# A change to a kernel

A Trainium2 kernel in raw Bass. Each change is traced through the code before it is run; then its result is given, and at the end why.

## The inputs

From the reference program:

~~~python
kernel_name = 'mk_adj_resnorm_d1_adj_r2_fb9445'
_drawn_inputs = setup_inputs
def setup_inputs(seed: int=0):
    np.random.seed(seed)
    _w = jnp.asarray
    def _rec_inputs():
        import jax
        import jax.numpy as jnp
        _gk = jax.random.key(seed)
        x = -9.806e-05 + 1 * jax.random.normal(jax.random.fold_in(_gk, 1), (4096, 64), jnp.float32)
        _w = (1.0 + jnp.arange(4096, dtype=jnp.float32)) ** (-0.5)
        _w = _w / _w.mean()
        _pij = jnp.clip(0.000488281 * _w[:, None] * _w[None, :], 0.0, 1.0)
        _a = jax.random.uniform(jax.random.fold_in(_gk, 2), (4096, 4096)) < _pij
        adj = _a.astype(jnp.int32)
        return (x, adj)
    x, adj = _rec_inputs()
    def _L0_gnn_setup():
        import jax, jax.numpy as jnp
        import numpy as np
        ALPHA = 0.2
        NEG_BIG = -9000000000000000.0
        key = jax.random.key(seed)
        k1, k2, k3, k4, k5 = jax.random.split(key, 5)
        N, M, F_in, F_out = (4096, 4096, 64, 64)
        item_embs = jax.random.normal(k1, (N, F_in), dtype=jnp.float32)
        entity_embs = jax.random.normal(k2, (M, F_in), dtype=jnp.float32)
        adj = jax.random.randint(k3, (N, M), 0, 2, dtype=jnp.int32)
        W = jax.random.normal(k4, (F_in, F_out), dtype=jnp.float32)
        a = jax.random.normal(k5, (2 * F_out, 1), dtype=jnp.float32)
        return {'item_embs': item_embs, 'entity_embs': entity_embs, 'adj': adj, 'W': W, 'a': a}
    _L0_gnn_all = _L0_gnn_setup()
    _L0_gnn_in = {k: v for k, v in _L0_gnn_all.items() if k in ('entity_embs', 'W', 'a')}
    del _L0_gnn_all
    return {'x': x, 'adj': adj, 'L0_gnn_entity_embs': _L0_gnn_in['entity_embs'], 'L0_gnn_W': _L0_gnn_in['W'], 'L0_gnn_a': _L0_gnn_in['a']}
def setup_inputs(seed=0):
    import zlib
    import numpy as np
    out = dict(_drawn_inputs(seed))
    spreads = {}
    factors = {}
    for name, (base, spread) in spreads.items():
        noise = np.random.default_rng([zlib.crc32(name.encode()), seed]).standard_normal(out[name].shape)
        drawn = base * np.exp(spread * noise) if base else spread * noise
        out[name] = jnp.asarray(drawn.astype(out[name].dtype))
    for name, factor in factors.items():
        out[name] = (out[name] * factor).astype(out[name].dtype)
    return out
~~~

## The kernel

This version passes the check below.

~~~python
import numpy as np
import concourse.bass as bass
from concourse import mybir
from contextlib import ExitStack
P = 128
N, M, F = 4096, 4096, 64
T = 8
SR = T * P
NG = N // SR
NT = N // P
NB = M // P
NP = NB // 2
H = M // 2
PH = 2 * NG
HB = NB // 2
V = 4
RING = 3 * T + T // 2
AHEAD = 4
FA = F + 1
ALPHA = 0.2
BIG = 8192.0
EPS = 1e-5
def attention_layernorm(nc, x, adj, ent, xT, entT, wT, aT, out):
    fp32, bf16, i32 = mybir.dt.float32, mybir.dt.bfloat16, mybir.dt.int32
    ALU, ACT, AX = mybir.AluOpType, mybir.ActivationFunctionType, mybir.AxisListType
    adj_t = adj.rearrange("(g p t) m -> g t p m", g=NG, p=P)
    x_g = x.rearrange("(g p t) f -> g p t f", g=NG, p=P)
    out_g = out.rearrange("(g p t) f -> g p t f", g=NG, p=P)
    ctx = ExitStack()
    with ctx:
        def sb(name, shape, dt):
            return ctx.enter_context(nc.sbuf_tensor(name, shape, dt))
        def sem(name):
            return ctx.enter_context(nc.semaphore(name))
        mask = sb("mask", [P, RING, H], bf16)
        qn = sb("qn", [P, M], bf16)
        found = sb("found", [P, H], bf16)
        pb = sb("pb", [P, N], fp32)
        ent_sb = sb("ent_sb", [P, NB, FA], fp32)
        x_sb = sb("x_sb", [P, T, F], fp32)
        leaky = sb("leaky", [P, 2, 2 * SR], fp32)
        wts = sb("wts", [P, 2, 2 * SR], fp32)
        diag = sb("diag", [P, 2, T, P], bf16)
        ident = sb("ident", [P, P], bf16)
        wT_sb = sb("wT_sb", [F, F], fp32)
        aT_sb = sb("aT_sb", [F, 2], fp32)
        wa = sb("wa", [F, 2], fp32)
        wa1_rep = sb("wa1_rep", [F, P], fp32)
        wa2_rep = sb("wa2_rep", [F, P], fp32)
        onesf = sb("onesf", [P, P], fp32)
        zrow = sb("zrow", [1, T // 2 * FA], bf16)
        qcol = sb("qcol", [P, NB], fp32)
        q_hi = sb("q_hi", [P, NB], fp32)
        q_lo = sb("q_lo", [P, NB], fp32)
        pcol = sb("pcol", [P, NT], fp32)
        qm = sb("qm", [P, 2], fp32)
        qg = sb("qg", [P, 2], fp32)
        qrange = sb("qrange", [P, 1], fp32)
        qinv = sb("qinv", [P, 1], fp32)
        qoff = sb("qoff", [P, 1], fp32)
        qmin = sb("qmin", [P, 1], fp32)
        top = sb("top", [P, 2, NT], fp32)
        empty = sb("empty", [P, NT], fp32)
        st = sb("st", [P, 4, T], fp32)
        ent_sum = sb("ent_sum", [P, FA], fp32)
        h = sb("h", [P, T, FA], fp32)
        e = sb("e", [P, T, F], fp32)
        y = sb("y", [P, T, F], fp32)
        rinv = sb("rinv", [P, T], fp32)
        mean = sb("mean", [P, T], fp32)
        var = sb("var", [P, T], fp32)
        rstd = sb("rstd", [P, T], fp32)
        mhalf = sb("mhalf", [P, T], fp32)
        y_out = sb("y_out", [P, T, F], fp32)
        turned = mask[0:F, 2 * T:3 * T, :].rearrange("p t m -> p (t m)").bitcast(fp32)
        xT_sb, entT_sb = turned[:, 0:N], turned[:, N:N + M]
        X = [ctx.enter_context(nc.psum_tensor(f"X{i}", [P, SR], fp32)) for i in range(2)]
        acc = [ctx.enter_context(nc.psum_tensor(f"acc{i}", [P, 512], fp32)) for i in range(2)]
        S = [ctx.enter_context(nc.psum_tensor(f"S{i}", [P, 512], fp32)) for i in range(2)]
        w_in = sem("w_in")
        xT_in = sem("xT_in")
        entT_in = sem("entT_in")
        ent_in = sem("ent_in")
        adj_in = [sem(f"adj_in{i}") for i in range(AHEAD)]
        x_in = sem("x_in")
        out_done = sem("out_done")
        ident_done = sem("ident_done")
        const_done = sem("const_done")
        wa_mm = sem("wa_mm")
        wa_done = sem("wa_done")
        cols_mm = sem("cols_mm")
        cols_done = sem("cols_done")
        qmax_done = sem("qmax_done")
        q_all = sem("q_all")
        q_step = sem("q_step")
        q_parts = sem("q_parts")
        rep_done = sem("rep_done")
        row_mm = sem("row_mm")
        q_rows = sem("q_rows")
        p_rows = sem("p_rows")
        sum_mm = sem("sum_mm")
        sum_done = sem("sum_done")
        top_done = sem("top_done")
        mask_done = sem("mask_done")
        st_step = sem("st_step")
        diag_done = sem("diag_done")
        x_done = sem("x_done")
        leaky_done = sem("leaky_done")
        z_done = sem("z_done")
        w_done = sem("w_done")
        w_used = sem("w_used")
        acc_free = sem("acc_free")
        ep_step = sem("ep_step")
        neg_done = sem("neg_done")
        exp_done = sem("exp_done")
        var_done = sem("var_done")
        rstd_done = sem("rstd_done")
        y_done = sem("y_done")
        block = ctx.enter_context(nc.Block())
        qneg = top[:, 0, 0:NB]
        def steps(eng, f, body, head=None):
            body(f, 0)
            if head:
                head()
            with eng.Fori(1, V) as v:
                body(f, v)
        def store(sp, g):
            sp.wait_ge(y_done, g + 1)
            sp.dma_start(out_g[g], y_out[:, :, :]).then_inc(out_done, 16)
            if g + 1 < NG:
                sp.dma_start(x_sb[:, :, :], x_g[g + 1]).then_inc(x_in, 16)
        def all_max(pool):
            pool.wait_ge(qmax_done, 2)
            pool.partition_all_reduce(qg[:, :], qm[:, :], P, bass.bass_isa.ReduceOp.max).then_inc(q_all, 1)
        def inverse_std(pool, g):
            pool.wait_ge(var_done, g + 1)
            pool.tensor_tensor(rstd[:, :], var[:, :], mhalf[:, :], ALU.pow).then_inc(rstd_done, 1)
        def elu_exp(act, g):
            act.wait_ge(neg_done, g + 1)
            act.activation(e[:, :, :], e[:, :, :], ACT.Exp).then_inc(exp_done, 1)
        @block.sync
        def _(sp):
            sp.dma_start(wT_sb[:, :], wT).then_inc(w_in, 16)
            sp.dma_start(aT_sb[:, :], aT).then_inc(w_in, 16)
            sp.dma_start(entT_sb, entT).then_inc(entT_in, 16)
            sp.dma_start(xT_sb, xT).then_inc(xT_in, 16)
            sp.dma_start(ent_sb[:, :, 0:F], ent.rearrange("(b p) f -> p b f", p=P)).then_inc(ent_in, 16)
            sp.dma_start(x_sb[:, :, :], x_g[0]).then_inc(x_in, 16)
            for g in range(NG):
                store(sp, g)
            sp.wait_ge(out_done, 16 * NG)
        @block.gpsimd
        def _(pool):
            pool.memset(ident[:, :], 0.0).then_inc(ident_done, 1)
            pool.wait_ge(ident_done, 1)
            pool.affine_select(out=ident[:, :], in_=ident[:, :], compare_op=ALU.not_equal, fill=1.0,
                               base=0, pattern=[[-1, P]], channel_multiplier=1).then_inc(ident_done, 1)
            def load(n):
                f, t = n // T, n % T
                if f == 2 and t == 0:
                    pool.wait_ge(cols_mm, 2)
                if n >= RING and (n - RING) % T == 0:
                    pool.wait_ge(x_done, HB * ((n - RING) // T + 1))
                col = H * (f % 2)
                pool.dma_start(mask[:, n % RING, :], adj_t[f // 2, t, :, col:col + H]).then_inc(adj_in[n % AHEAD], 16)
            for n in range(AHEAD):
                load(n)
            all_max(pool)
            for n in range(PH * T):
                f, t = n // T, n % T
                pool.wait_ge(adj_in[n % AHEAD], 16 * (n // AHEAD + 1))
                part = mask[:, n % RING, :]
                pool.tensor_scalar(part, part, 1.0, 0.0, ALU.min, ALU.max).then_inc(mask_done, 1)
                if n + AHEAD < PH * T:
                    load(n + AHEAD)
                if f >= 4 and f % 2 == 0 and t == T - 1:
                    inverse_std(pool, f // 2 - 2)
            for g in range(NG - 2, NG):
                inverse_std(pool, g)
        @block.scalar
        def _(act):
            for c in range(8):
                act.wait_ge(row_mm, 9 + c)
                act.activation(pb[:, 512 * c:512 * c + 512], S[c % 2][:, :], ACT.Copy).then_inc(p_rows, 1)
            act.wait_ge(p_rows, 8)
            act.wait_ge(q_parts, 1)
            def weights(slot, block):
                for b in range(2):
                    part = wts[:, slot, SR * b:SR * b + SR]
                    act.activation(part, part, ACT.Exp, bias=q_lo[:, bass.ds(block + b, 1)]).then_inc(w_done, 1)
            def scores(f, v):
                for c in range(2):
                    k = HB // 2 * f + 2 * v + c
                    if not (f == 0 and isinstance(v, int)):
                        act.wait_ge(z_done, 2 * k - 2)
                        weights(c, (HB * (f % 2) - 4 + NB) % NB + 2 * c if isinstance(v, int)
                                else HB * (f % 2) + 4 * v + 2 * c - 4)
                    for b in range(2):
                        act.activation(leaky[:, c, SR * b:SR * b + SR], pb[:, SR * (f // 2):SR * (f // 2) + SR],
                                       ACT.Relu, bias=q_hi[:, bass.ds(HB * (f % 2) + 4 * v + 2 * c + b, 1)],
                                       scale=1 - ALPHA).then_inc(leaky_done, 1)
            for f in range(PH):
                steps(act, f, scores)
                if f % 2 == 0 and f >= 2:
                    elu_exp(act, f // 2 - 1)
            for k in range(NP * NG - 2, NP * NG):
                act.wait_ge(z_done, 2 * k + 2)
                weights(k % 2, 2 * (k % NP))
            elu_exp(act, NG - 1)
        @block.vector
        def _(dve):
            dve.memset(onesf[:, :], 1.0)
            dve.memset(zrow[:, :], 0.0)
            dve.memset(mhalf[:, :], -0.5)
            dve.memset(ent_sb[:, :, F:FA], 1.0).then_inc(const_done, 1)
            dve.wait_ge(wa_mm, 1)
            dve.tensor_copy(wa[:, :], S[0][0:F, 0:2]).then_inc(wa_done, 1)
            dve.wait_ge(cols_mm, 1)
            dve.tensor_copy(qcol[:, :], S[1][:, 0:NB]).then_inc(cols_done, 1)
            dve.wait_ge(cols_done, 1)
            dve.tensor_reduce(qm[:, 0:1], qcol[:, :], AX.X, ALU.max).then_inc(qmax_done, 1)
            dve.tensor_scalar(q_hi[:, :], qcol[:, :], 1 - ALPHA, None, ALU.mult)
            dve.tensor_scalar(q_lo[:, :], qcol[:, :], ALPHA, None, ALU.mult).then_inc(q_parts, 1)
            dve.tensor_scalar(qneg, qcol[:, :], -1.0, None, ALU.mult).then_inc(q_step, 1)
            dve.wait_ge(q_step, 1)
            dve.tensor_reduce(qm[:, 1:2], qneg, AX.X, ALU.max).then_inc(qmax_done, 1)
            dve.wait_ge(q_all, 1)
            dve.tensor_scalar(qmin[:, :], qg[:, 1:2], -1.0, None, ALU.mult)
            dve.scalar_tensor_tensor(qrange[:, :], qg[:, 0:1], 1e-3, qg[:, 1:2], ALU.add, ALU.add).then_inc(q_step, 1)
            dve.wait_ge(q_step, 2)
            dve.tensor_scalar(qrange[:, :], qrange[:, :], 1.02, None, ALU.mult).then_inc(q_step, 1)
            dve.wait_ge(q_step, 3)
            dve.reciprocal(qinv[:, :], qrange[:, :]).then_inc(q_step, 1)
            dve.wait_ge(q_step, 4)
            dve.tensor_tensor(qoff[:, :], qg[:, 1:2], qinv[:, :], ALU.mult).then_inc(q_step, 1)
            dve.tensor_scalar(wa2_rep[:, :], onesf[0:F, :], wa[:, 1:2], qinv[0:F, :], ALU.mult,
                              ALU.mult).then_inc(rep_done, 1)
            dve.tensor_scalar(wa1_rep[:, :], onesf[0:F, :], wa[:, 0:1], None, ALU.mult).then_inc(rep_done, 1)
            dve.wait_ge(q_step, 5)
            for c in range(8):
                dve.wait_ge(row_mm, 1 + c)
                dve.tensor_scalar(qn[:, 512 * c:512 * c + 512], S[c % 2][:, :], qoff[:, :], 2.0 ** -7, ALU.add,
                                  ALU.max).then_inc(q_rows, 1)
            dve.wait_ge(q_rows, 8)
            def search(f, t):
                dve.wait_ge(mask_done, T * f + t + 1)
                if T * f + t:
                    dve.wait_ge(top_done, T * f + t)
                dve.tensor_tensor_reduce(out=found[:, :], in0=mask[:, (T * f + t) % RING, :], in1=qn[:, H * (f % 2):H * (f % 2) + H],
                                         scale=1.0, scalar=0.0, op0=ALU.mult, op1=ALU.max,
                                         accum_out=top[:, f % 2, T * (f // 2) + t:T * (f // 2) + t + 1]).then_inc(top_done, 1)
            def make_diag(g):
                s = slice(T * g, T * g + T)
                n = 6 * g
                dve.wait_ge(top_done, 2 * T * (g + 1))
                dve.tensor_tensor(st[:, 3], top[:, 0, s], top[:, 1, s], ALU.max).then_inc(st_step, 1)
                dve.wait_ge(st_step, n + 1)
                dve.tensor_scalar(empty[:, s], st[:, 3], 0.0, None, ALU.is_le)
                dve.tensor_scalar(st[:, 0], st[:, 3], qrange[:, :], qmin[:, :], ALU.mult, ALU.add).then_inc(st_step, 1)
                dve.wait_ge(st_step, n + 2)
                dve.tensor_tensor(st[:, 1], st[:, 0], pcol[:, s], ALU.add).then_inc(st_step, 1)
                dve.wait_ge(st_step, n + 3)
                dve.tensor_scalar(st[:, 2], st[:, 1], 0.0, 1 - ALPHA, ALU.max, ALU.mult).then_inc(st_step, 1)
                dve.wait_ge(st_step, n + 4)
                dve.scalar_tensor_tensor(st[:, 2], st[:, 0], ALPHA, st[:, 2], ALU.mult, ALU.add).then_inc(st_step, 1)
                dve.wait_ge(st_step, n + 5)
                dve.tensor_scalar(st[:, 3], st[:, 2], -1.0, BIG, ALU.mult, ALU.add).then_inc(st_step, 1)
                dve.wait_ge(st_step, n + 6)
                dve.tensor_tensor(diag[:, g % 2], ident[:, :].unsqueeze(1).to_broadcast([P, T, P]),
                                  st[:, 3].unsqueeze(2).to_broadcast([P, T, P]), ALU.mult).then_inc(diag_done, 1)
            def exponents(k):
                for b in range(2):
                    if k >= 2:
                        dve.wait_ge(w_used, 2 * k - 3 + b)
                    dve.wait_ge(x_done, 2 * k + b + 1)
                    dve.wait_ge(leaky_done, 2 * k + b + 1)
                    dve.scalar_tensor_tensor(wts[:, k % 2, SR * b:SR * b + SR], X[b][:, :], -BIG,
                                             leaky[:, k % 2, SR * b:SR * b + SR], ALU.add, ALU.add).then_inc(z_done, 1)
            def phase(f):
                for t in range(T):
                    if f + 2 < PH:
                        search(f + 2, t)
                        if f % 2 == 1 and t == T - 1:
                            make_diag(f // 2 + 1)
                    if f % 2 == 0 and f >= 2 and t == 2:
                        take_sums(f // 2 - 1)
                    exponents(HB // 2 * f + t)
                    if f % 2 == 0 and f >= 2 and t == 2:
                        attend(f // 2 - 1)
                if f % 2 == 0 and f >= 2:
                    finish(f // 2 - 1)
            def take_sums(g):
                dve.wait_ge(w_used, NB * g + NB)
                for t in range(T):
                    ins = dve.scalar_tensor_tensor(h[:, t, :], ent_sum[:, :], empty[:, T * g + t:T * g + t + 1],
                                                   acc[t // (T // 2)][:, FA * (t % (T // 2)):FA * (t % (T // 2)) + FA],
                                                   ALU.mult, ALU.add)
                ins.then_inc(acc_free, 1)
            chained = [0]
            def chain(ins):
                chained[0] += 1
                ins.then_inc(ep_step, 1)
                dve.wait_ge(ep_step, chained[0])
            def spread(a):
                return a[:, :].unsqueeze(2).to_broadcast([P, T, F])
            def attend(g):
                dve.wait_ge(acc_free, g + 1)
                dve.wait_ge(x_in, 16 * (g + 1))
                chain(dve.reciprocal(rinv[:, :], h[:, :, F]))
                chain(dve.tensor_tensor(y[:, :, :], h[:, :, 0:F], spread(rinv), ALU.mult))
                chain(dve.tensor_tensor(y[:, :, :], y[:, :, :], x_sb[:, :, :], ALU.add))
                dve.tensor_scalar(e[:, :, :], y[:, :, :], 0.0, None, ALU.min).then_inc(neg_done, 1)
                chain(dve.scalar_tensor_tensor(y[:, :, :], y[:, :, :], 0.0, x_sb[:, :, :], ALU.max, ALU.add))
            def finish(g):
                dve.wait_ge(exp_done, g + 1)
                chain(dve.scalar_tensor_tensor(y[:, :, :], e[:, :, :], -1.0, y[:, :, :], ALU.add, ALU.add))
                chain(dve.tensor_reduce(mean[:, :], y[:, :, :], AX.X, ALU.add))
                chain(dve.tensor_scalar(mean[:, :], mean[:, :], 1.0 / F, None, ALU.mult))
                chain(dve.tensor_tensor(y[:, :, :], y[:, :, :], spread(mean), ALU.subtract))
                chain(dve.tensor_tensor(e[:, :, :], y[:, :, :], y[:, :, :], ALU.mult))
                chain(dve.tensor_reduce(var[:, :], e[:, :, :], AX.X, ALU.add))
                dve.tensor_scalar(var[:, :], var[:, :], 1.0 / F, EPS, ALU.mult, ALU.add).then_inc(var_done, 1)
                dve.wait_ge(rstd_done, g + 1)
                if g >= 1:
                    dve.wait_ge(out_done, 16 * g)
                dve.tensor_tensor(y_out[:, :, :], y[:, :, :], spread(rstd), ALU.mult).then_inc(y_done, 1)
            for f in range(2):
                for t in range(T):
                    search(f, t)
            dve.wait_ge(cols_mm, 2)
            dve.tensor_copy(pcol[:, :], S[1][:, NB:NB + NT]).then_inc(cols_done, 1)
            dve.wait_ge(sum_mm, 1)
            dve.tensor_copy(ent_sum[:, :], S[0][:, 0:FA]).then_inc(sum_done, 1)
            dve.wait_ge(cols_done, 2)
            dve.wait_ge(sum_done, 1)
            make_diag(0)
            for f in range(PH):
                phase(f)
            take_sums(NG - 1)
            attend(NG - 1)
            finish(NG - 1)
        @block.tensor
        def _(pe):
            pe.wait_ge(w_in, 32)
            pe.matmul(S[0][0:F, 0:2], wT_sb[:, :], aT_sb[:, :], start=True, stop=True).then_inc(wa_mm, 1)
            pe.wait_ge(wa_done, 1)
            pe.wait_ge(entT_in, 16)
            for b in range(NB):
                ins = pe.matmul(S[1][:, b:b + 1], entT_sb[:, P * b:P * b + P], wa[:, 1:2], start=True, stop=True)
            ins.then_inc(cols_mm, 1)
            pe.wait_ge(rep_done, 1)
            pe.wait_ge(cols_done, 1)
            for c in range(8):
                if c >= 2:
                    pe.wait_ge(q_rows, c - 1)
                pe.matmul(S[c % 2][:, :], wa2_rep[:, :], entT_sb[:, 512 * c:512 * c + 512],
                          start=True, stop=True).then_inc(row_mm, 1)
            pe.wait_ge(rep_done, 2)
            pe.wait_ge(xT_in, 16)
            for c in range(8):
                if c < 2:
                    pe.wait_ge(q_rows, 7 + c)
                else:
                    pe.wait_ge(p_rows, c - 1)
                pe.matmul(S[c % 2][:, :], wa1_rep[:, :], xT_sb[:, 512 * c:512 * c + 512],
                          start=True, stop=True).then_inc(row_mm, 1)
            pe.wait_ge(p_rows, 8)
            for t in range(NT):
                ins = pe.matmul(S[1][:, NB + t:NB + t + 1], xT_sb[:, P * t:P * t + P], wa[:, 0:1], start=True, stop=True)
            ins.then_inc(cols_mm, 1)
            pe.wait_ge(ent_in, 16)
            pe.wait_ge(const_done, 1)
            for b in range(NB):
                ins = pe.matmul(S[0][:, 0:FA], onesf[:, :], ent_sb[:, b, :], start=(b == 0), stop=(b == NB - 1))
            ins.then_inc(sum_mm, 1)
            pe.wait_ge(ident_done, 2)
            def turn(f, v, c, b):
                for t in range(T):
                    ins = pe.matmul(X[b][:, P * t:P * t + P], mask[:, (T * f + t) % RING, bass.ds((4 * v + 2 * c + b) * P, P)],
                                    diag[:, f // 2 % 2, t, :], start=True, stop=True)
                ins.then_inc(x_done, 1)
            def weigh(block, slot, b):
                for t in range(T):
                    ins = pe.matmul(acc[t // (T // 2)][:, FA * (t % (T // 2)):FA * (t % (T // 2)) + FA],
                                    wts[:, slot, SR * b + P * t:SR * b + P * t + P],
                                    ent_sb[:, block + b, :], start=False, stop=True, skip_group_check=True)
                ins.then_inc(w_used, 1)
            def step(f, v):
                head = isinstance(v, int)
                for c in range(2):
                    k = HB // 2 * f + 2 * v + c
                    for b in range(2):
                        if not (head and k == 0):
                            pe.wait_ge(z_done, 2 * k + b - 1)
                        turn(f, v, c, b)
                        if not (head and f == 0):
                            pe.wait_ge(w_done, 2 * k - 3 + b)
                            weigh((HB * (f % 2) - 4 + NB) % NB + 2 * c if head else HB * (f % 2) + 4 * v + 2 * c - 4,
                                  c, b)
            def clear_acc(g):
                if g >= 1:
                    pe.wait_ge(acc_free, g)
                for a in acc:
                    pe.matmul(a[:, 0:T // 2 * FA], zrow[0:1, 0:P], zrow[0:1, :], start=True, stop=True)
            for f in range(PH):
                if f % 2 == 0:
                    pe.wait_ge(diag_done, f // 2 + 1)
                steps(pe, f, step, head=(lambda: clear_acc(f // 2)) if f % 2 == 0 else None)
            for c in range(2):
                for b in range(2):
                    pe.wait_ge(w_done, NB * NG - 3 + 2 * c + b)
                    weigh(NB - 4 + 2 * c, c, b)
def kernel(x, adj, L0_gnn_entity_embs, L0_gnn_W, L0_gnn_a):
    import concourse.bacc as bacc
    from concourse.bass_utils import run_bass_kernel_spmd
    x, adj, ent = np.asarray(x), np.asarray(adj), np.asarray(L0_gnn_entity_embs)
    w, a = np.asarray(L0_gnn_W), np.asarray(L0_gnn_a)
    xT = x.reshape(NG, P, T, F).transpose(3, 0, 2, 1).reshape(F, N)
    arrays = {"x": x, "adj": adj, "ent": ent, "xT": xT, "entT": ent.T, "wT": w.T, "aT": a.reshape(2, F).T}
    arrays = {k: np.ascontiguousarray(v) for k, v in arrays.items()}
    nc = bacc.Bacc("TRN2", target_bir_lowering=False, num_devices=1)
    args = {k: nc.dram_tensor(f"{k}_dram", v.shape, mybir.dt.from_np(v.dtype), kind="ExternalInput").ap()
            for k, v in arrays.items()}
    out = nc.dram_tensor("out_dram", (N, F), mybir.dt.float32, kind="ExternalOutput").ap()
    attention_layernorm(nc, **args, out=out)
    r = run_bass_kernel_spmd(nc, [{f"{k}_dram": v for k, v in arrays.items()}], core_ids=[0])
    return r.results[0]["out_dram"]
~~~

## The check

Each version is built for the chip and then run in the instruction-level simulator with its race detector on. The run must end, and the outputs must be finite and agree with the reference within bounds. A version can fail by a data race, a semaphore race, a deadlock, NaN or inf, wrong values, a read of memory that it has not written, or a refusal by the build. The simulator fills memory that was never written with NaN and refuses most reads of bytes that still belong to an earlier tile.

## Change 1, to the kernel above

~~~diff
--- before.py
+++ after.py
@@ -48,7 +48,8 @@
         wa1_rep = sb("wa1_rep", [F, P], fp32)
         wa2_rep = sb("wa2_rep", [F, P], fp32)
         onesf = sb("onesf", [P, P], fp32)
-        zrow = sb("zrow", [1, T // 2 * FA], bf16)
+        identf = sb("identf", [P, P], fp32)
+        acc_sb = sb("acc_sb", [FA, SR], fp32)
         qcol = sb("qcol", [P, NB], fp32)
         q_hi = sb("q_hi", [P, NB], fp32)
         q_lo = sb("q_lo", [P, NB], fp32)
@@ -75,7 +76,7 @@
         turned = mask[0:F, 2 * T:3 * T, :].rearrange("p t m -> p (t m)").bitcast(fp32)
         xT_sb, entT_sb = turned[:, 0:N], turned[:, N:N + M]
         X = [ctx.enter_context(nc.psum_tensor(f"X{i}", [P, SR], fp32)) for i in range(2)]
-        acc = [ctx.enter_context(nc.psum_tensor(f"acc{i}", [P, 512], fp32)) for i in range(2)]
+        acc = [ctx.enter_context(nc.psum_tensor(f"acc{i}", [FA, 512], fp32)) for i in range(2)]
         S = [ctx.enter_context(nc.psum_tensor(f"S{i}", [P, 512], fp32)) for i in range(2)]
         w_in = sem("w_in")
         xT_in = sem("xT_in")
@@ -110,6 +111,8 @@
         w_done = sem("w_done")
         w_used = sem("w_used")
         acc_free = sem("acc_free")
+        sums_done = sem("sums_done")
+        sums_free = sem("sums_free")
         ep_step = sem("ep_step")
         neg_done = sem("neg_done")
         exp_done = sem("exp_done")
@@ -152,7 +155,10 @@
         @block.gpsimd
         def _(pool):
             pool.memset(ident[:, :], 0.0).then_inc(ident_done, 1)
-            pool.wait_ge(ident_done, 1)
+            pool.memset(identf[:, :], 0.0).then_inc(ident_done, 1)
+            pool.wait_ge(ident_done, 2)
+            pool.affine_select(out=identf[:, :], in_=identf[:, :], compare_op=ALU.not_equal, fill=1.0,
+                               base=0, pattern=[[-1, P]], channel_multiplier=1).then_inc(ident_done, 1)
             pool.affine_select(out=ident[:, :], in_=ident[:, :], compare_op=ALU.not_equal, fill=1.0,
                                base=0, pattern=[[-1, P]], channel_multiplier=1).then_inc(ident_done, 1)
             def load(n):
@@ -161,20 +167,17 @@
                     pool.wait_ge(cols_mm, 2)
                 if n >= RING and (n - RING) % T == 0:
                     pool.wait_ge(x_done, HB * ((n - RING) // T + 1))
+                if n >= AHEAD:
+                    pool.wait_ge(mask_done, n - AHEAD + 1)
                 col = H * (f % 2)
                 pool.dma_start(mask[:, n % RING, :], adj_t[f // 2, t, :, col:col + H]).then_inc(adj_in[n % AHEAD], 16)
             for n in range(AHEAD):
                 load(n)
             all_max(pool)
-            for n in range(PH * T):
-                f, t = n // T, n % T
-                pool.wait_ge(adj_in[n % AHEAD], 16 * (n // AHEAD + 1))
-                part = mask[:, n % RING, :]
-                pool.tensor_scalar(part, part, 1.0, 0.0, ALU.min, ALU.max).then_inc(mask_done, 1)
-                if n + AHEAD < PH * T:
-                    load(n + AHEAD)
-                if f >= 4 and f % 2 == 0 and t == T - 1:
-                    inverse_std(pool, f // 2 - 2)
+            for n in range(AHEAD, PH * T):
+                load(n)
+                if n % (2 * T) == T - 1 and n > 4 * T:
+                    inverse_std(pool, n // (2 * T) - 2)
             for g in range(NG - 2, NG):
                 inverse_std(pool, g)
         @block.scalar
@@ -210,7 +213,6 @@
         @block.vector
         def _(dve):
             dve.memset(onesf[:, :], 1.0)
-            dve.memset(zrow[:, :], 0.0)
             dve.memset(mhalf[:, :], -0.5)
             dve.memset(ent_sb[:, :, F:FA], 1.0).then_inc(const_done, 1)
             dve.wait_ge(wa_mm, 1)
@@ -242,11 +244,18 @@
                 dve.tensor_scalar(qn[:, 512 * c:512 * c + 512], S[c % 2][:, :], qoff[:, :], 2.0 ** -7, ALU.add,
                                   ALU.max).then_inc(q_rows, 1)
             dve.wait_ge(q_rows, 8)
-            def search(f, t):
-                dve.wait_ge(mask_done, T * f + t + 1)
-                if T * f + t:
-                    dve.wait_ge(top_done, T * f + t)
-                dve.tensor_tensor_reduce(out=found[:, :], in0=mask[:, (T * f + t) % RING, :], in1=qn[:, H * (f % 2):H * (f % 2) + H],
+            def clamp(n):
+                part = mask[:, n % RING, :]
+                dve.wait_ge(adj_in[n % AHEAD], 16 * (n // AHEAD + 1))
+                dve.tensor_scalar(part, part, 1.0, 0.0, ALU.min, ALU.max).then_inc(mask_done, 1)
+            def search(n):
+                if n + 1 < PH * T:
+                    clamp(n + 1)
+                f, t = n // T, n % T
+                dve.wait_ge(mask_done, n + 1)
+                if n:
+                    dve.wait_ge(top_done, n)
+                dve.tensor_tensor_reduce(out=found[:, :], in0=mask[:, n % RING, :], in1=qn[:, H * (f % 2):H * (f % 2) + H],
                                          scale=1.0, scalar=0.0, op0=ALU.mult, op1=ALU.max,
                                          accum_out=top[:, f % 2, T * (f // 2) + t:T * (f // 2) + t + 1]).then_inc(top_done, 1)
             def make_diag(g):
@@ -279,23 +288,31 @@
             def phase(f):
                 for t in range(T):
                     if f + 2 < PH:
-                        search(f + 2, t)
+                        search(T * (f + 2) + t)
                         if f % 2 == 1 and t == T - 1:
                             make_diag(f // 2 + 1)
                     if f % 2 == 0 and f >= 2 and t == 2:
+                        take_acc(f // 2 - 1)
+                    exponents(HB // 2 * f + t)
+                    if f % 2 == 0 and f >= 2 and t == 3:
                         take_sums(f // 2 - 1)
-                    exponents(HB // 2 * f + t)
-                    if f % 2 == 0 and f >= 2 and t == 2:
                         attend(f // 2 - 1)
                 if f % 2 == 0 and f >= 2:
                     finish(f // 2 - 1)
+            def take_acc(g):
+                dve.wait_ge(w_used, NB * g + NB)
+                if g:
+                    dve.wait_ge(sums_done, g)
+                for a in range(2):
+                    ins = dve.tensor_copy(acc_sb[:, 512 * a:512 * a + 512], acc[a][:, :])
+                ins.then_inc(acc_free, 1)
             def take_sums(g):
-                dve.wait_ge(w_used, NB * g + NB)
+                dve.wait_ge(sums_done, g + 1)
                 for t in range(T):
                     ins = dve.scalar_tensor_tensor(h[:, t, :], ent_sum[:, :], empty[:, T * g + t:T * g + t + 1],
-                                                   acc[t // (T // 2)][:, FA * (t % (T // 2)):FA * (t % (T // 2)) + FA],
+                                                   S[t // (T // 2)][:, FA * (t % (T // 2)):FA * (t % (T // 2)) + FA],
                                                    ALU.mult, ALU.add)
-                ins.then_inc(acc_free, 1)
+                ins.then_inc(sums_free, 1)
             chained = [0]
             def chain(ins):
                 chained[0] += 1
@@ -304,7 +321,7 @@
             def spread(a):
                 return a[:, :].unsqueeze(2).to_broadcast([P, T, F])
             def attend(g):
-                dve.wait_ge(acc_free, g + 1)
+                dve.wait_ge(sums_free, g + 1)
                 dve.wait_ge(x_in, 16 * (g + 1))
                 chain(dve.reciprocal(rinv[:, :], h[:, :, F]))
                 chain(dve.tensor_tensor(y[:, :, :], h[:, :, 0:F], spread(rinv), ALU.mult))
@@ -324,9 +341,9 @@
                 if g >= 1:
                     dve.wait_ge(out_done, 16 * g)
                 dve.tensor_tensor(y_out[:, :, :], y[:, :, :], spread(rstd), ALU.mult).then_inc(y_done, 1)
-            for f in range(2):
-                for t in range(T):
-                    search(f, t)
+            clamp(0)
+            for n in range(2 * T):
+                search(n)
             dve.wait_ge(cols_mm, 2)
             dve.tensor_copy(pcol[:, :], S[1][:, NB:NB + NT]).then_inc(cols_done, 1)
             dve.wait_ge(sum_mm, 1)
@@ -336,6 +353,7 @@
             make_diag(0)
             for f in range(PH):
                 phase(f)
+            take_acc(NG - 1)
             take_sums(NG - 1)
             attend(NG - 1)
             finish(NG - 1)
@@ -373,43 +391,39 @@
             for b in range(NB):
                 ins = pe.matmul(S[0][:, 0:FA], onesf[:, :], ent_sb[:, b, :], start=(b == 0), stop=(b == NB - 1))
             ins.then_inc(sum_mm, 1)
-            pe.wait_ge(ident_done, 2)
-            def turn(f, v, c, b):
+            pe.wait_ge(ident_done, 4)
+            def turn(i):
+                f = i // HB
+                if i >= 2:
+                    pe.wait_ge(z_done, i - 1)
                 for t in range(T):
-                    ins = pe.matmul(X[b][:, P * t:P * t + P], mask[:, (T * f + t) % RING, bass.ds((4 * v + 2 * c + b) * P, P)],
+                    ins = pe.matmul(X[i % 2][:, P * t:P * t + P], mask[:, (T * f + t) % RING, P * (i % HB):P * (i % HB) + P],
                                     diag[:, f // 2 % 2, t, :], start=True, stop=True)
                 ins.then_inc(x_done, 1)
-            def weigh(block, slot, b):
+            def weigh(i):
+                pe.wait_ge(w_done, i + 1)
+                for a in range(2):
+                    ins = pe.matmul(acc[a][:, :], ent_sb[:, i % NB, :], wts[:, i // 2 % 2, SR * (i % 2) + 512 * a:SR * (i % 2) + 512 * a + 512],
+                                    start=(i % NB == 0), stop=(i % NB == NB - 1))
+                ins.then_inc(w_used, 1)
+            def turn_back(g):
+                pe.wait_ge(acc_free, g + 1)
+                if g:
+                    pe.wait_ge(sums_free, g)
                 for t in range(T):
-                    ins = pe.matmul(acc[t // (T // 2)][:, FA * (t % (T // 2)):FA * (t % (T // 2)) + FA],
-                                    wts[:, slot, SR * b + P * t:SR * b + P * t + P],
-                                    ent_sb[:, block + b, :], start=False, stop=True, skip_group_check=True)
-                ins.then_inc(w_used, 1)
-            def step(f, v):
-                head = isinstance(v, int)
-                for c in range(2):
-                    k = HB // 2 * f + 2 * v + c
-                    for b in range(2):
-                        if not (head and k == 0):
-                            pe.wait_ge(z_done, 2 * k + b - 1)
-                        turn(f, v, c, b)
-                        if not (head and f == 0):
-                            pe.wait_ge(w_done, 2 * k - 3 + b)
-                            weigh((HB * (f % 2) - 4 + NB) % NB + 2 * c if head else HB * (f % 2) + 4 * v + 2 * c - 4,
-                                  c, b)
-            def clear_acc(g):
-                if g >= 1:
-                    pe.wait_ge(acc_free, g)
-                for a in acc:
-                    pe.matmul(a[:, 0:T // 2 * FA], zrow[0:1, 0:P], zrow[0:1, :], start=True, stop=True)
-            for f in range(PH):
-                if f % 2 == 0:
-                    pe.wait_ge(diag_done, f // 2 + 1)
-                steps(pe, f, step, head=(lambda: clear_acc(f // 2)) if f % 2 == 0 else None)
-            for c in range(2):
-                for b in range(2):
-                    pe.wait_ge(w_done, NB * NG - 3 + 2 * c + b)
-                    weigh(NB - 4 + 2 * c, c, b)
+                    ins = pe.transpose(S[t // (T // 2)][:, FA * (t % (T // 2)):FA * (t % (T // 2)) + FA],
+                                       acc_sb[:, P * t:P * t + P], identf[0:FA, 0:FA])
+                ins.then_inc(sums_done, 1)
+            for i in range(NB * NG + 4):
+                if i < NB * NG:
+                    if i % NB == 0:
+                        pe.wait_ge(diag_done, i // NB + 1)
+                    turn(i)
+                if i >= 4:
+                    if i % NB == 4 and i > 4:
+                        turn_back(i // NB - 1)
+                    weigh(i - 4)
+            turn_back(NG - 1)
 def kernel(x, adj, L0_gnn_entity_embs, L0_gnn_W, L0_gnn_a):
     import concourse.bacc as bacc
     from concourse.bass_utils import run_bass_kernel_spmd
~~~

### Trace

1. The diff, in order.
- `zrow` goes. `identf` [128,128] fp32 and `acc_sb` [65,1024] fp32 come.
- `acc` becomes two [65,512] PSUM tensors.
- Semaphores `sums_done` and `sums_free` are new.
- Pool: a second memset and affine_select for `identf`. `load(n)` now waits on `mask_done`. The clamp leaves Pool, and the loop becomes load plus `inverse_std`.
- Vector: `clamp(n)` is new, and `search(n)` calls `clamp(n + 1)` first. `take_acc` copies `acc` to `acc_sb`; `take_sums` reads `S` and increments `sums_free`; `attend` waits on `sums_free`.
- Tensor: the loop is unrolled over i, `weigh` has its operands swapped, `turn_back` transposes `acc_sb` into `S`, and `clear_acc` goes.

2. Space. Growth is 512 + 4096 - 520 = 4088 bytes per partition. Large items: mask 114688, qn 8192, found 4096, pb 16384, ent_sb 8320, leaky and wts 32768, diag 4096, x_sb/e/y/y_out 8192, h 2080, acc_sb 4096. These give 202912; the small tensors add 4052, so 206964 in all. The Trainium skill (SBUF) gives about 208 KiB usable, 212992 bytes, so about 6 KB remain. PSUM: X takes 4 banks, acc 2, S 2, which makes 8. Both fit.

3. `identf` and `ident`. The two memsets bring `ident_done` to 2, Pool waits for 2, and the selects bring it to 4. PE waits for 4 before the first `turn`. `identf` is written before PE uses it. Closed.

4. New PE operands. `weigh` uses stationary `ent_sb[:, i % NB, :]` [128,65] and moving `wts` [128,512], with output [65,512], one bank. With i % 32 == 0, `start` is true, and each `acc[a]` is its own bank, so no other group's bits are cleared. The transpose has input [65,128], identity [65,65] and output [128,65], all fp32. Four outputs of 65 columns end at column 260, within the bank. Legal.

5. Do the PE and Vector counts agree in the steady state? `turn(4)` waits `z_done` 3; `weigh(0)` follows and waits `w_done` 1. ACT at k=2 waits `z_done` 2, then does `weights` for k=0. `exponents(2)` waits `w_used` 1 for b=0, which `weigh(0)` gives without needing `exponents(2)`. The reuse of wts slot k % 2, half b, needs `w_used` 2k-3+b, exactly the count after `weigh(2(k-2)+b)`. `turn(i)` overwrites X[i % 2] after `z_done` i-1, the read of i-2. Consistent.

6. The epilogue hand-off for g=0. In phase 2, t=2, `take_acc(0)` waits `w_used` 32, that is `weigh(31)`, issued after `turn(35)`, which needs `z_done` 34. Exponents k=16 and 17 have brought it to 36. `turn_back(0)` stands at i=36 after `turn(36)` and waits `acc_free` 1, given by `take_acc(0)`. `weigh(32)` comes next, and `exponents(18)` wants `w_used` 33, available. `take_sums(0)` at t=3 waits `sums_done` 1. It runs. S is free by then: `pcol` and `ent_sum` were copied by Vector earlier in its queue than `take_acc`, which stands behind the `cols_done` and `sum_done` waits.

7. The load protocol. Pool issues `load(n)` for n >= 4 after `mask_done` n-3, so clamp n-4 has finished and its `adj_in` wait has been met. Two loads never share an open semaphore count. At n=4 the wait is `mask_done` 1, from `clamp(0)`. At n=16 there is also `cols_mm` 2; PE reaches it through `q_rows` 8 and `p_rows` 8, both signalled without `load(16)`. Ring reuse at n=28 waits `x_done` 16. Vector needs load 28 in `search(27)`, phase 1, t=3, when all turns of phase 0 have been made. No cycle here.

8. Does `inverse_std` in the load loop block a load that Vector still needs? The Pool lines are `load(n)`, then `if n % (2 * T) == T - 1 and n > 4 * T:` `inverse_std(pool, n // (2 * T) - 2)`. With T=8 this fires at n=39 (39 % 16 = 7, 39 > 32) for g = 39 // 16 - 2 = 0, and at n=55 for g=1. `inverse_std(pool, 0)` begins with `pool.wait_ge(var_done, 1)`. Pool therefore issues load 40 only after `var_done` reaches 1.

9. Who brings `var_done` to 1? Only `finish(0)`, which stands at the end of `phase(2)`, after its t loop. In that loop `search(T * (f + 2) + t)` is `search(32 + t)`. At t=7 it is `search(39)`, and since 39 + 1 < 64 it first calls `clamp(40)`.

10. `clamp(40)` waits `adj_in[40 % 4]`, that is `adj_in[0]`, for 16 * (40 // 4 + 1) = 176. Loads 0, 4, ..., 36 are ten loads and give 160. The eleventh is load 40. Vector waits for load 40 before reaching `finish(0)`; Pool waits for `finish(0)` before issuing load 40. Each stream is in order, and no other line increments `var_done` or `adj_in[0]`.

11. Could the removed code have shown the same cycle? There Pool at n=39 clamped, issued `load(43)` and only then called `inverse_std(0)`. Vector's `search(39)` wanted `mask_done` 40, already given. The new loop stops after load 39, with nothing ahead, while Vector now looks one tile ahead. The cycle comes from the change.

12. Is an earlier failure present, up to phase 2, t=7? `clamp` writes the mask in place after the DMA wait, `search` waits `mask_done` n+1, and PE reads behind `diag_done`, which follows `top_done`. `take_acc(0)` reads `acc` after `w_used` 32, and `weigh(32)` follows `acc_free` 1. `attend(0)` waits `sums_free` 1. `ent_sb[:, :, F:FA]` is written before `const_done`. No race or unwritten read appears.

13. Weighing: the builder has no operand to refuse, and the data paths order correctly. The crossed wait between Pool's `var_done` 1 and Vector's `adj_in[0]` 176 holds on every schedule, so the run is expected to stop in phase 2.

Verdict before the run: it deadlocks (chance of passing: 3 in 100).

### Result

The version deadlocked.

~~~text
DeadlockException: Deadlock detected!
simulate(): machine quiescent with 46 timeline(s) still parked — deadlock:
  core 0 I-1448: parked on SemWait { wait: SyncWait { sync_type: semaphore, id: 104, ant_name: Some("adj_in0"), wait_mode: sem_ge_imm, wait_value: Some(176), wait_reg: None }, receive_overhead_ns: 7 }
  core 0 I-163: parked on SemWait { wait: SyncWait { sync_type: semaphore, id: 141, ant_name: Some("var_done"), wait_mode: sem_ge_imm, wait_value: Some(1), wait_reg: None }, receive_overhead_ns: 35 }
  core 0 I-2781: parked on SemWait { wait: SyncWait { sync_type: semaphore, id: 132, ant_name: Some("z_done"), wait_mode: sem_ge_imm, wait_value: Some(47), wait_reg: None }, receive_overhead_ns: 29 }
[cut]
~~~

## Trying a fix

Steps 8 to 10 found this: Vector is parked in `clamp(40)` on `adj_in0` at 176, Pool in `inverse_std(pool, 0)` on `var_done` at 1, and PE's `z_done` 47 follows in `turn(48)`. The repair must issue load 40, and likewise load 56, before `inverse_std`. The message is cut after these three.

~~~diff
--- before.py
+++ after.py
@@ -177,5 +177,5 @@
             for n in range(AHEAD, PH * T):
                 load(n)
-                if n % (2 * T) == T - 1 and n > 4 * T:
+                if n % (2 * T) == T and n > 4 * T:
                     inverse_std(pool, n // (2 * T) - 2)
             for g in range(NG - 2, NG):
~~~

Pool now calls `inverse_std` after loads 40 and 56, with g still 0 and 1. These are the last tiles that Vector clamps before `finish(0)` and `finish(1)`. Load 40 needs only `mask_done` 37, and load 44's `x_done` 48 wait comes afterwards. The last two groups stay behind all loads. Space is unchanged. The remaining risk lies in the later `turn_back` rounds, which the first run never reached; their counts agree for g=1. Chance of passing: 88 in 100.

The patched version passed the check.

The run confirms in the simulator that all four groups finish with correct values, the later `turn_back` rounds included; the version was not run on a chip. The patch cures the fault by moving the two calls behind loads 40 and 56, and keeps all that the change set out to do. Loads 41 to 43 now stand behind `finish(0)`, and loads 57 to 59 behind `finish(1)`; the kernel before the change issued them before the matching `inverse_std`. The check asks for no other repair.

## Why change 1 failed

The deciding rule comes from the code: each stream stops at its own unmet wait, so a call that blocks Pool must stand behind every load that Vector needs before it can signal. Before the change, loads ran four tiles ahead of Pool's clamp, and Vector did not look ahead. The Trainium skill (debugging hangs) lists unsatisfiable semaphore waits as a cause of hangs, so a chip would hang too; not run.

The trace in hindsight. The forecast was right, and by the real cause. Steps 8 to 10 decided it, and the message prints both waits with the predicted values. Step 11 rightly names what kept the passing kernel clear of the cycle: Vector's `search(39)` wanted only `mask_done` 40, already given before `inverse_std(0)`, and Vector did not look one tile ahead. The space sum in step 2 recounts to 206964 bytes, and the build did produce a program. The patched version's pass supports steps 4 to 7 and 12 in the simulator, since the repair leaves those lines alone.

To carry over. When one stream issues loads and also waits for a signal from the engine that uses them, list for each such wait the last load already issued and the highest load that the other engine needs before it can signal. The first must not be lower than the second. Check this again whenever the load loop's run-ahead or the consumer's look-ahead changes.
